# A change to a kernel

A Trainium2 kernel in raw Bass. Each change is traced through the code before it is run; then its result is given, and at the end why.

## The inputs

From the reference program:

~~~python
kernel_name = 'mk_conv_preact_d2_conv_nchw384_ee4bc8'
~~~

The reference program's inputs, by name, type and shape:

~~~text
x: float32 [16, 384, 32, 32]
L0_conv_qkv_w: float32 [1152, 384]
L0_conv_proj_w: float32 [384, 384]
L0_conv_proj_b: float32 [384]
L1_conv_Wf: float32 [384, 384]
L1_conv_bf: float32 [384]
L1_conv_Wv: float32 [384, 384]
L1_conv_bv: float32 [384]
L1_conv_Wp: float32 [384, 384]
L1_conv_bp: float32 [384]
L1_conv_sim_alpha: float32 [1]
L1_conv_sim_beta: float32 [1]
~~~

## The kernel

This version passes the check below. Parts that the changes do not touch are left out, as marked.

~~~python
from contextlib import ExitStack
import concourse.bass as bass
from concourse import mybir
P = 128
C, KC = 384, 3
N = 1024
HEADS0, DH0 = 12, 32
GROUPS, HPG = 3, 4
HEADS1, DH1 = 8, 48
QUADS, QT = 4, 256
CENT = 16
HM = HEADS1 * CENT
STEPS = 16
SCALE0 = float(DH0) ** -0.5
GN_GROUPS, GN_EPS = 32, 1e-5
NORM_EPS2 = 1e-24
VW = C + 1
# ... lines 18 to 21 left out
def work_items():
    at = [[] for _ in range(GROUPS * STEPS + 1)]
    spread = [0, 0, 4, 5, 4, 6, 4, 5, 4, 5, 4, 5, 4, 5, 4, 5]
    last = [0, 0, 2, 3, 2, 3, 2, 3, 2, 3, 2, 3, 2, 3, 2, 0]
    for g in range(GROUPS):
# ... lines 27 to 36 left out
        if g < GROUPS - 1:
            at[(g + 1) * STEPS + 1].append(("nm", 1))
    at[9].append(("gs1", 0))
    at[12].append(("gs2", 0))
# ... lines 41 to 53 stand in the diff
            + [("nm", 1)] + [("qk1", c) for c in range(8)])
PRE_N = len(PRE_WORK)
assert WORK_N % 2 == 0 and PRE_N % 2 == 0
def layer1_items():
# ... lines 58 to 83 stand in the diff
L1_N = len(L1)
L1_D = sum(w == "D" for _, _, _, w in L1)
L1_A = L1_N - L1_D
def freed_before(n):
    bank = L1[n][2]
    for m in range(n - 1, -1, -1):
        if L1[m][2] == bank:
# ... lines 91 to 96 stand in the diff
    f32, f32r = mybir.dt.float32, mybir.dt.float32r
    ALU, ACT, AX = mybir.AluOpType, mybir.ActivationFunctionType, mybir.AxisListType
    ctx = ExitStack()
    with ctx:
        def sb(name, shape, dt=f32):
            return ctx.enter_context(nc.sbuf_tensor(name, shape, dt))
# ... lines 103 to 105 left out
        ident = cst[:, C_ID:C_ID + P]
        grp_avg = cst[:, C_GA:C_GA + 96].rearrange("p (k g) -> p k g", k=KC)
        mask_hm = cst[:, C_BD:C_BD + C]
        mask_d = cst[:, C_MD:C_MD + 24].rearrange("p (k h) -> p k h", k=KC)
        sel_q = cst[0:64, C_SEL:C_SEL + 512].rearrange("p (q n) -> p q n", q=QUADS)
        grp_back = cst[64:96, C_SEL:C_SEL + C].rearrange("p (k c) -> p k c", k=KC)
        gcr = cst[96:97, C_SEL:C_SEL + 512]
        first_w = cst[:, C_W16:C_W16 + CENT]
        ones = cst[:, C_ONE:C_ONE + P]
# ... lines 115 to 122 left out
        bfb = sb("bfb", [64, C])
# ... lines 124 to 126 left out
        xs = sb("xs", [P, 2, KC, N])
# ... lines 128 to 130 left out
        ks = sb("ks", [P, 2, HPG, N], f32r)
        vt0 = sb("vt0", [P, 8, C])
        arena = sb("arena", [P, 8192])
        prob = arena[:, 0:6144].rearrange("p (r n) -> p r n", r=6)
        psums = arena[:, 6144:8192].rearrange("p (r n) -> p r n", r=2)
        xn1 = arena[:, 0:3072].rearrange("p (k q n) -> p k q n", k=KC, q=QUADS)
        vt1 = arena[:, 3072:3072 + 8 * VW].rearrange("p (t n) -> p t n", t=8)
        pool1 = arena[:, 3072:3840].rearrange("p (k n) -> p k n", k=KC)
        gmat = arena[:, 6152:6152 + 1536].rearrange("p (k n) -> p k n", k=KC)
# ... lines 140 to 168 stand in the diff
        mxs = sb("mxs", [P, 16])
        mw = sb("mw", [P, 16])
        rs = sb("rs", [P, 1])
        bank = [ctx.enter_context(nc.psum_tensor(f"bank{i}", [P, 2 if i in (0, 2) else 1, 512], f32))
# ... lines 173 to 175 left out
        obank, dbank = bank[4][:, 0, :], bank[5][:, 0, :]
        lb = {0: bank[0][:, 0, :], 1: bank[0][:, 1, :], 2: bank[1][:, 0, :], 3: bank[1][:, 1, :],
              6: obank, 7: dbank}
        const_in = sem("const_in")
# ... lines 180 to 182 left out
        exp_done = sem("exp_done")
        pv_done = sem("pv_done")
        sum_done = sem("sum_done")
        den_done = sem("den_done")
        o_copied = sem("o_copied")
        den_copied = sem("den_copied")
# ... lines 189 to 195 left out
        nm_ready = sem("nm_ready")
        nm_in = sem("nm_in")
        mv_ready = sem("mv_ready")
        var_ready = sem("var_ready")
        rstd_ready = sem("rstd_ready")
        gb_ready = sem("gb_ready")
        sc_ready = sem("sc_ready")
# ... lines 203 to 205 left out
        l_act = sem("l_act")
# ... lines 207 to 209 left out
        cnorm_ready = sem("cnorm_ready")
        crn_ready = sem("crn_ready")
        cen_ready = sem("cen_ready")
        bd_ready = sem("bd_ready")
        sq_used = sem("sq_used")
# ... lines 215 to 226 left out
        def quad_view(ap, q):
            f1, f2 = divmod(q, 2)
# ... lines 229 to 231 left out
        def _(sp):
            def stack(n, buf):
                for h in range(HPG):
# ... lines 235 to 237 left out
                    for row, src in ((0, k_hi), (32, k_hi), (64, k_lo)):
                        sp.dma_start(ks[row:row + 32, buf, h, :].bitcast(f32), src).then_inc(stack_in[h], 16)
                    for row, src in ((0, q_hi), (32, q_lo), (64, q_hi)):
                        sp.dma_start(qs[row:row + 32, buf, :, h, :].bitcast(f32),
                                     src.rearrange("p (a n) -> p a n", a=2)).then_inc(stack_in[h], 16)
# ... lines 243 to 249 stand in the diff
            for t, src in ((wqkv, qkv_t), (wproj, proj_t), (wf, wf_t), (wfn, wf_n), (wv, wv_t), (wp, wp_t)):
                sp.dma_start(t[:, :, :], src.rearrange("(k p) n -> p k n", p=P)).then_inc(const_in, 16)
            for k in range(KC):
                sp.dma_start(xs[:, 1, k, :], x[1, k * P:k * P + P, :]).then_inc(x_in, 16)
            for t, src in ((pb_c, proj_b), (bp_c, bp), (bf_c, bf)):
# ... lines 255 to 261 stand in the diff
            stack(0, 0)
            for half in range(2):
                sp.wait_ge(nm_ready, half + 1)
                maxima(0, half)
            sp.wait_ge(qk_lo, 16)
# ... lines 267 to 271 left out
                    def count(per, n):
                        return it * (2 * per) + (j * per + n)
# ... lines 274 to 293 left out
        def _(pe):
            mm = nc.tensor.matmul
# ... lines 296 to 317 left out
                return last
            def max_rows(out):
# ... lines 320 to 326 stand in the diff
                pe.wait_ge(work_free, i + 1)
                if kind == "gs1":
# ... lines 329 to 347 left out
            with pe.Fori(0, PAIRS) as it:
                for j in range(2):
                    def count(per, n):
                        return it * (2 * per) + (j * per + n)
# ... lines 352 to 354 left out
                    def fill(g, kind, a):
# ... lines 356 to 372 left out
                            pe.wait_ge(mv_ready, count(2, 2))
                            group_stats(out).then_inc(work_ready, 1)
# ... lines 375 to 381 stand in the diff
                        items = list(WORK[S]) if S < len(WORK) else []
                        def work_item():
                            if items:
                                fill(g, *items.pop(0))
                        for p in range(2):
                            if S < GROUPS * STEPS:
                                t = 2 * S + p
                                if kb == 0 and p == 0:
                                    pe.wait_ge(nm_in, count(6 * 32, 32 * (2 * g + half + 1)))
                                pe.wait_ge(exp_done, count(96, t + 1))
# ... lines 392 to 398 left out
                        if 1 <= S <= GROUPS * STEPS:
# ... lines 400 to 403 left out
                            pe.wait_ge(exp_done, count(96, 2 * T + 4))
                            for h in range(HPG):
                                r = slice(32 * h, 32 * h + 32)
                                last = mm(obank[r, :], vt0[:, tkb, tg * P + 32 * h:tg * P + 32 * h + 32],
                                          prob[:, (2 * T + h // 2) % 6, (h % 2) * 512:(h % 2) * 512 + 512],
                                          start=(tkb == 0), stop=(tkb == 7))
# ... lines 410 to 430 stand in the diff
                            pe.wait_ge(l_act, count(L1_A, 1 + freed))
                        elif before == "D":
                            pe.wait_ge(l_dve, count(L1_D, 1 + freed))
                        if kind == "proj":
# ... lines 435 to 437 left out
                            if a == 3:
                                pe.wait_ge(den_copied, count(6, 1 + 6))
# ... lines 440 to 456 left out
                        elif kind in ("f", "v"):
# ... lines 458 to 460 left out
                            w = wf if kind == "f" else wv
                            for k in range(KC):
# ... lines 463 to 469 stand in the diff
                                last = mm(out[:, 64 * k:64 * k + 64], cen[:, k * P:k * P + P], ident[0:64, 0:64],
                                          start=True, stop=True)
                        elif kind == "gc":
                            pe.wait_ge(bd_ready, count(1, 1))
# ... lines 474 to 478 left out
                        elif kind == "num":
                            if a == 0:
                                pe.wait_ge(l_act, count(L1_A, 1 + act_items("G", 2)))
                                pe.wait_ge(l_dve, count(L1_D, 1 + sum(w == "D" for _, _, _, w in L1[:L1_AT["gc", 0] + 1])))
# ... lines 483 to 513 left out
        def _(act):
# ... lines 515 to 520 left out
            act.sem_inc(l_act, 1)
            act.wait_ge(sc_ready, 1)
            for k in range(KC):
                norm0(0, k).then_inc(xn_ready, 1)
            for i, (kind, a) in enumerate(PRE_WORK):
                if kind in ("qk", "qk1"):
# ... lines 527 to 530 left out
                    nc.scalar.activation(qkn[:, a // 4, 0, (a % 4) * 256:(a % 4) * 256 + 256], work[i % 2][:, 0:256],
                                         ACT.Copy).then_inc(qk_hi, 1)
            with act.Fori(0, PAIRS) as it:
                for j in range(2):
                    def count(per, n):
# ... lines 536 to 542 stand in the diff
                        g, s = divmod(S, STEPS)
                        if S < GROUPS * STEPS:
                            for p in range(2):
# ... lines 546 to 552 stand in the diff
                                    H = S // 8 - 1
                                    act.wait_ge(pv_done, count(48, 3 + 8 * (H + 1)))
                                    nc.scalar.activation(ao[:, H // 2, (H % 2) * 512:(H % 2) * 512 + 512], obank,
                                                         ACT.Copy).then_inc(o_copied, 1)
                                if p == 0 and S % 8 == 2 and S > 8:
                                    copy_denominators(S // 8 - 1)
# ... lines 559 to 565 stand in the diff
                                    for h in range(HPG):
                                        act.wait_ge(stack_in[h], count(3 * 96, 96 * (g + 2)))
                                act.wait_ge(work_ready, count(WORK_N, PRE_N + done + 1))
                                nc.scalar.activation(qkn[:, a // 4, 0, (a % 4) * 256:(a % 4) * 256 + 256],
                                                     work[done % 2][:, 0:256], ACT.Copy).then_inc(qk_hi, 1)
# ... lines 571 to 573 left out
                        if S in (17, 18, 19):
                            if S == 17:
                                act.wait_ge(sc_ready, count(2, 2))
                                act.wait_ge(work_ready, count(WORK_N, PRE_N + qk_end + 1))
                            norm0(1 - j, S - 17).then_inc(xn_ready, 1)
                    def item(kind, a):
                        n = L1_AT[kind, a]
                        act.wait_ge(l_ready, count(L1_N, n + 1))
                        return lb[L1[n][2]]
# ... lines 583 to 588 stand in the diff
                        for k in range(KC):
                            src = xs[:, j, k, 512 * f1:512 * f1 + 512].rearrange("p (y f x) -> p f y x", y=16, f=2)
                            dst = xn1[:, k, 2 * f1:2 * f1 + 2, :].rearrange("p f (y x) -> p f y x", y=16)
# ... lines 592 to 619 stand in the diff
            linked = [0]
            base = [0]
            def link(ins):
                linked[0] += 1
                ins.then_inc(chain, 1)
                dve.wait_ge(chain, base[0] + linked[0])
            def channel_stats(slot, k, half):
                v.bn_stats(st6[:, k, half, :], xs[:, slot, k, half * 512:half * 512 + 512])
            def channel_moments():
                for k in range(KC):
                    last = v.bn_aggr(mv[:, k, :], st6[:, k, :, :])
                link(last)
                link(v.tensor_tensor(mxs[:, 0:KC], mv[:, :, 0], mv[:, :, 0], ALU.mult))
                v.tensor_tensor(mv[:, :, 1], mv[:, :, 1], mxs[:, 0:KC], ALU.add).then_inc(mv_ready, 1)
            G = slice(64, 96)
            g_scale, g_shift, g_mean, g_sq, g_var = (gst[G, i:i + 1] for i in range(5))
            def group_variance():
                link(v.scalar_tensor_tensor(out=g_var, in0=g_mean, scalar=g_mean, in1=g_sq, op0=ALU.mult, op1=ALU.subtract))
                v.tensor_scalar(g_var, g_var, -1.0, GN_EPS, ALU.mult, ALU.add).then_inc(var_ready, 1)
            def group_shift():
                v.scalar_tensor_tensor(out=g_shift, in0=g_mean, scalar=-1.0, in1=g_scale,
                                       op0=ALU.mult, op1=ALU.mult).then_inc(gb_ready, 1)
            def max_item(m, out):
                i = m // 2 % 16
                v.tensor_reduce(mx[:, m // 32, i, m % 2:m % 2 + 1], out, AX.X, ALU.max).then_inc(work_free, 1)
# ... lines 645 to 652 stand in the diff
            dve.sem_inc(work_free, 2)
            dve.sem_inc(sq_used, 2)
# ... lines 655 to 663 stand in the diff
                for half in range(2):
                    last = v.bn_stats(st6[:, k, half, :], xs[:, 0, k, half * 512:half * 512 + 512])
            link(last)
            channel_moments()
            for i, (kind, a) in enumerate(PRE_WORK):
# ... lines 669 to 675 left out
                elif kind == "nm":
                    dve.wait_ge(work_ready, i + 1)
                    dve.wait_ge(nm_in, 32 * a)
# ... lines 679 to 704 left out
            with dve.Fori(0, PAIRS) as it:
                base[0] = it * CHAIN_PAIR
                for j in range(2):
                    def count(per, n):
                        return it * (2 * per) + (j * per + n)
# ... lines 710 to 741 left out
                    def late(kind, a=0):
                        for what, m in LATE_WORK.get((kind, a), ()):
                            use(3 if what == "nm" else 2, what, m)
                    def denominators_part(H, i):
                        if i == 0:
                            dve.wait_ge(den_copied, count(6, 1 + H + 1))
                        r = rden[:, i * P:i * P + P]
                        ins = v.reciprocal(r, r)
                        if i == 3:
                            link(ins)
                            o = ao[:, H // 2, (H % 2) * 512:(H % 2) * 512 + 512]
                            v.tensor_tensor(o, o, rden[:, :], ALU.mult).then_inc(ao_done, 1)
                    for S in range(GROUPS * STEPS + 1):
# ... lines 755 to 761 left out
                        if S == 11:
                            dve.wait_ge(rstd_ready, count(2, 2))
                            group_shift()
                        for kind, a in WORK[S]:
                            use(g, kind, a)
                        if S == 5:
# ... lines 768 to 777 stand in the diff
                        assert sum(w == "D" for _, _, _, w in L1[:n]) == freed[0], (kind, a)
                        dve.wait_ge(l_ready, count(L1_N, n + 1))
                        return lb[L1[n][2]]
                    def read(ins, then=False):
                        freed[0] += 1
                        ins.then_inc(l_dve, 1)
                        if then:
                            dve.wait_ge(l_dve, count(L1_D, 1 + freed[0]))
                    for i in range(6):
                        oc, half = divmod(i, 2)
                        o = xs[:, j, oc, half * 512:half * 512 + 512]
                        read(v.scalar_tensor_tensor(out=o, in0=item("proj", i), scalar=pb_c[:, oc:oc + 1], in1=o,
                                                    op0=ALU.add, op1=ALU.add), then=True)
                        last = v.bn_stats(st6[:, oc, half, :], o)
# ... lines 792 to 860 stand in the diff
                        return ap.unsqueeze(2).to_broadcast((P, 2 * HEADS1, CENT))
                    def cosines(q):
                        dve.wait_ge(rn_ready, count(QUADS, q + 1))
                        read(v.tensor_tensor(hmview(cosb), hmview(item("num", q)[:, 0:QT]),
                                             over_centres(rn[:, 2 * q:2 * q + 2, :].rearrange("p t h -> p (t h)")), ALU.mult), then=True)
                        dve.sem_inc(cos_ready, 1)
                    def sigmoids(q):
                        dve.wait_ge(sexp_ready, count(QUADS, q + 1))
                        link(v.tensor_scalar(cosb, cosb, 1.0, None, ALU.add))
                        link(v.reciprocal(sig, cosb))
                    def only_first_largest(q):
                        link(v.tensor_reduce(mxs[:, :], hmview(sig), AX.X, ALU.max))
                        link(v.tensor_tensor(hmview(eq), hmview(sig), over_centres(mxs[:, :]), ALU.is_equal))
                        link(v.tensor_tensor(hmview(wgt), hmview(eq),
                                             first_w.unsqueeze(1).to_broadcast((P, 2 * HEADS1, CENT)), ALU.mult))
                        link(v.tensor_reduce(mw[:, :], hmview(wgt), AX.X, ALU.max))
                        link(v.tensor_tensor(hmview(eq), hmview(wgt), over_centres(mw[:, :]), ALU.is_equal))
                        if q >= 2:
                            dve.wait_ge(l_ready, count(L1_N, L1_AT["sT", q - 2] + 1))
                        v.tensor_tensor(simm[:, q % 2, :], eq, sig, ALU.mult).then_inc(sim_ready, 1)
                    def aggregates(q):
                        out = item("agg", q)
                        link(v.reciprocal(rs[:, :], out[:, C:VW]))
                        read(v.scalar_tensor_tensor(out=agg, in0=out[:, 0:C], scalar=rs[:, :], in1=mask_hm,
                                                    op0=ALU.mult, op1=ALU.mult), then=True)
                        v.tensor_tensor(agg, agg, bvm[:, :], ALU.add).then_inc(agg_ready, 1)
                    def outputs(q):
                        for kind, ocs in (("outa", (0, 1)), ("outb", (2,))):
                            out = item(kind, q)
                            for e, oc in enumerate(ocs):
                                o = quad_view(xs[:, j, oc, :], q)
                                ins = v.scalar_tensor_tensor(out=o, in0=out[:, e * QT:e * QT + QT].rearrange("p (y x) -> p y x", y=16),
                                                             scalar=bp_c[:, oc:oc + 1], in1=o, op0=ALU.add, op1=ALU.add)
                            read(ins, then=(kind == "outb"))
# ... lines 895 to 936 stand in the diff
                    pool.wait_ge(cnorm_ready, count(1, 1))
                    nc.gpsimd.tensor_tensor(cn2[:, 1, :], cn2[:, 0, :], neg_half[0:64, :].to_broadcast((64, HEADS1)),
                                            ALU.pow).then_inc(crn_ready, 1)
                    for q in range(QUADS):
                        pool.wait_ge(norm_ready, count(QUADS, q + 1))
# ... lines 942 to 948 stand in the diff
    c = np.zeros((P, C_COLS), np.float32)
    c[:, C_ID:C_ID + P] = np.eye(P)
# ... lines 951 to 989 left out
~~~

## The check

Each version is built for the chip and then run in the instruction-level simulator with its race detector on. The run must end, and the outputs must be finite and agree with the reference within bounds. A version can fail by a data race, a semaphore race, a deadlock, NaN or inf, wrong values, a read of memory that it has not written, or a refusal by the build. The simulator fills memory that was never written with NaN and refuses most reads of bytes that still belong to an earlier tile.

## Change 1, to the kernel above

~~~diff
--- before.py
+++ after.py
@@ -41,13 +41,13 @@
     return at
 WORK = work_items()
 LATE_WORK, tile = {}, 32
-for after, n in ((("vp", 0), 2), (("vp", 1), 2), (("vp", 2), 2), (("vp", 3), 2), (("vp", 4), 2), (("proj", 0), 1),
-                 (("proj", 1), 1), (("proj", 2), 1), (("proj", 3), 1), (("proj", 4), 1), (("proj", 5), 1),
-                 (("gs1", 0), 4), (("vp", 6), 2), (("gs2", 0), 5), (("vc", 0), 5)):
+for after, n in ((("vp", 0), 2), (("vp", 1), 2), (("vp", 2), 2), (("proj", 0), 1), (("proj", 1), 1), (("proj", 2), 1),
+                 (("proj", 3), 1), (("proj", 4), 1), (("proj", 5), 1), (("gs1", 0), 2), (("gs2", 0), 2), (("f", 0), 2),
+                 (("v", 0), 2), (("vc", 0), 2), (("f", 1), 2), (("v", 1), 2), (("f", 2), 2), (("v", 2), 2), (("f", 3), 2)):
     LATE_WORK[after] = [("max", tile + i) for i in range(n)]
     tile += n
 assert tile == 64
-LATE_WORK["f", 1] = [("nm", 1)]
+LATE_WORK["f", 5] = [("nm", 1)]
 WORK_N = sum(map(len, WORK)) + sum(map(len, LATE_WORK.values()))
 PRE_WORK = ([("gs1", 0), ("gs2", 0)] + [("qk", c) for c in range(8)] + [("v", t) for t in range(8)]
             + [("max", m) for m in range(32)] + [("nm", 0)] + [("max", m) for m in range(32, 64)]
@@ -58,26 +58,18 @@
     out = [("vp", i, 2 + i % 2, "A") for i in range(5)]
     out += [("proj", i, (0, 1, 6, 7, 0, 1)[i], "D") for i in range(6)]
     out += [("gs1", 0, 6, "D"), ("vp", 5, 3, "A"), ("vp", 6, 2, "A"), ("gs2", 0, 7, "D"), ("vp", 7, 3, "A")]
-    out += [("cen", 0, 6, "D"), ("vc", 0, 7, "A")]
-    for t in range(8):
-        out += [("f", t, t % 2, "A"), ("v", t, 6 + t % 2, "D")]
-        if t == 2:
-            out += [("cenT", 0, 2, "D")]
-        if t == 4:
-            out += [("gc", 0, 3, "D")]
-        if t in (5, 6, 7):
-            out += [("G", t - 5, 2 + (t - 5) % 2, "A")]
-    out += [("num", 0, 0, "D"), ("num", 1, 1, "D"), ("agg", 0, 2, "D"), ("sT", 0, 6, "A")]
-    for q in range(QUADS):
-        out += [("aT", q, 6 + q % 2, "A")]
-        if q + 2 < QUADS:
-            out += [("num", q + 2, q % 2, "D")]
-        out += [("MT", q, 2 + q % 2, "A")]
-        if q + 1 < QUADS:
-            out += [("agg", q + 1, 2 + (q + 1) % 2, "D")]
-        out += [("outa", q, 0, "D"), ("outb", q, 1, "D")]
-        if q + 1 < QUADS:
-            out += [("sT", q + 1, 6 + (q + 1) % 2, "A")]
+    order = ("f0 v0 cen0/2D vc0/3A f1 v1 cenT0/2D f2 v2 gc0/3D G0/2A f3 v3 G1/3A G2/2A num0/3D f4 v4 agg0/2D sT0/3A num1/2D f5 v5 "
+             "aT0/3A f6 v6 MT0/2A agg1/3D outa0/1D outb0/7D num2/2D f7 v7 sT1/3A aT1/1A MT1/2A agg2/3D outa1/7D "
+             "outb1/0D num3/1D sT2/6A aT2/2A MT2/3A agg3/7D outa2/0D outb2/1D sT3/6A aT3/2A MT3/3A outa3/7D outb3/0D")
+    for name in order.split():
+        name, _, place = name.partition("/")
+        kind, i = name[:-1], int(name[-1])
+        if kind == "f":
+            out += [(kind, i, i % 2, "A")]
+        elif kind == "v":
+            out += [(kind, i, 6 + i % 2, "D")]
+        else:
+            out += [(kind, i, int(place[0]), place[1])]
     return out
 L1 = layer1_items()
 L1_AT = {(k, i): n for n, (k, i, _, _) in enumerate(L1)}
@@ -91,6 +83,9 @@
             who = L1[m][3]
             return who, sum(w == who for _, _, _, w in L1[:m + 1])
     return None, 0
+def sums(step, pair):
+    quad, i = divmod(step, 4)
+    return 6 * quad + 2 * (max(i, 1) - 1) + pair + 1
 def act_items(kind, i):
     return sum(w == "A" for _, _, _, w in L1[:L1_AT[kind, i] + 1])
 def conv_kernel(nc, samples, x, qkv_t, proj_t, proj_b, wf_t, wf_n, bf, wv_t, bv, wp_t, bp, alpha, beta, consts, y):
@@ -140,29 +135,29 @@
         ao = sb("ao", [P, KC, N])
         aof = ao[:, :, :].rearrange("p k n -> p (k n)")
         bdc = aof[:, 0:1536].rearrange("p (k n) -> p k n", k=KC)
+        pxn = aof[:, 0:KC * 64].rearrange("p (k n) -> p k n", k=KC)
         sig = aof[:, 0:256]
         eq = aof[:, 256:512]
         wgt = aof[:, 512:768]
         cosb = aof[:, 768:1024]
         simm = aof[:, 1024:1536].rearrange("p (b n) -> p b n", b=2)
         sq = aof[:, 1536:2304].rearrange("p (b n) -> p b n", b=2)
-        agg = aof[:, 1536:1920]
-        aggt = aof[:, 1920:2304].rearrange("p (k n) -> p k n", k=KC)
+        agg = arena[:, 7688:7688 + C]
         cen = aof[0:64, 2304:2688]
         csq = aof[0:64, 2688:3072]
         mts = aof[:, 2304:2688]
         simt = aof[:, 2688:2944]
         vcx = sb("vcx", [64, VW])
         rden = sb("rden", [P, 512])
+        aggt = rden[:, 0:C].rearrange("p (k n) -> p k n", k=KC)
         mx = sb("mx", [P, 2, 16, 2])
         nmx = sb("nmx", [P, 16])
-        nmp = sb("nmp", [16, 2, P], f32r)
+        nmp = sb("nmp", [P, KC, P], f32r)
         st6 = sb("st6", [P, KC, 2, 6])
         mv = sb("mv", [P, KC, 2])
         gst = sb("gst", [P, 8])
         sc0 = sb("sc0", [P, KC, 2])
         sc1 = sb("sc1", [P, KC, 2])
-        pxn = sb("pxn", [P, KC, 64])
         cn2 = sb("cn2", [64, 2, HEADS1])
         nsq = sb("nsq", [P, 8, HEADS1])
         rn = sb("rn", [P, 8, HEADS1])
@@ -243,7 +238,7 @@
             def maxima(buf, half):
                 for part in range(2):
                     dst = qs[96 + part:97 + part, buf, half, :, :].bitcast(f32).rearrange("o h n -> o (h n)")
-                    sp.dma_start(dst, nmp[:, part, :].bitcast(f32)).then_inc(nm_in, 16)
+                    sp.dma_start(dst, nmp[0:16, part, :].bitcast(f32)).then_inc(nm_in, 16)
             for k in range(KC):
                 sp.dma_start(xs[:, 0, k, :], x[0, k * P:k * P + P, :]).then_inc(x_in, 16)
             sp.dma_start(cst[:, :], consts).then_inc(const_in, 16)
@@ -255,7 +250,8 @@
                 for k in range(KC):
                     sp.dma_start(t[:, k:k + 1], src[k * P:k * P + P].rearrange("(p o) -> p o", o=1)).then_inc(const_in, 16)
             sp.dma_start(bvm[:, :], bv.rearrange("(o c) -> o c", o=1).to_broadcast((P, C))).then_inc(const_in, 16)
-            sp.dma_start(bfb[:, :], bf.rearrange("(o c) -> o c", o=1).to_broadcast((64, C))).then_inc(const_in, 16)
+            for dst, rows in ((bfb[:, :], 64), (aof[96:99, 0:C], 3)):
+                sp.dma_start(dst, bf.rearrange("(o c) -> o c", o=1).to_broadcast((rows, C))).then_inc(const_in, 16)
             sp.dma_start(nalpha, alpha.rearrange("(o c) -> o c", o=1).to_broadcast((P, 1))).then_inc(const_in, 16)
             sp.dma_start(nbeta, beta.rearrange("(o c) -> o c", o=1).to_broadcast((P, 1))).then_inc(const_in, 16)
             sp.wait_ge(qk_lo, 8)
@@ -320,7 +316,7 @@
                 return nc.tensor.transpose(out[0:16, 0:P], nmx[:, :], ident)
             pe.sem_inc(pv_done, 3)
             pe.sem_inc(den_done, 1)
-            pe.wait_ge(const_in, 16 * 20)
+            pe.wait_ge(const_in, 16 * 21)
             pe.wait_ge(const_done, 1)
             for i, (kind, a) in enumerate(PRE_WORK):
                 out = work[i % 2]
@@ -375,7 +371,17 @@
                         else:
                             pe.wait_ge(gb_ready, count(2, 2))
                             group_back(out).then_inc(work_ready, 1)
-                    for S in range(GROUPS * STEPS + 4):
+                    def denominators(d):
+                        if d % 2 == 0:
+                            pe.wait_ge(den_copied, count(6, 1 + d // 2))
+                        pe.wait_ge(sum_done, count(72, 6 + 6 * (d + 1)))
+                        for h in range(HPG):
+                            r = slice(32 * h, 32 * h + 32)
+                            last = mm(dbank[r, :], ones[:, 0:32],
+                                      psums[:, h // 2, (h % 2) * 512:(h % 2) * 512 + 512],
+                                      start=(d % 2 == 0), stop=(d % 2 == 1))
+                        last.then_inc(den_done, 1)
+                    for S in range(GROUPS * STEPS + 1):
                         g, s = divmod(S, STEPS)
                         half, kb = divmod(s, 8)
                         u = 3 * j + g
@@ -410,21 +416,14 @@
                             last.then_inc(pv_done, 1)
                         work_item()
                         work_item()
-                        if S >= 3 and S % 2 == 1 and (S - 3) // 2 < 24:
-                            d = (S - 3) // 2
-                            if d % 4 == 0:
-                                pe.wait_ge(den_copied, count(6, 1 + d // 4))
-                            pe.wait_ge(sum_done, count(48, 2 * d + 6))
-                            for h in range(HPG):
-                                r = slice(32 * h, 32 * h + 32)
-                                last = mm(dbank[r, :], ones[:, 0:32],
-                                          psums[:, h // 2, (h % 2) * 512:(h % 2) * 512 + 512],
-                                          start=(d % 4 == 0), stop=(d % 4 == 3))
-                            last.then_inc(den_done, 1)
+                        if S > 4 and S % 4 == 1:
+                            denominators((S - 5) // 4)
                         while len(items) > 0:
                             work_item()
                     pe.wait_ge(exp_done, count(96, 98))
                     for n, (kind, a, bk, who) in enumerate(L1):
+                        if (kind, a) == ("vp", 2):
+                            denominators(11)
                         out = lb[bk]
                         before, freed = freed_before(n)
                         if before == "A":
@@ -463,7 +462,7 @@
                                 last = mm(out[:, 0:C], xn1[:, k, q, hf * P:hf * P + P], w[:, k, :],
                                           start=(k == 0), stop=(kind == "v" and k == KC - 1))
                             if kind == "f":
-                                last = mm(out[:, 0:C], ones[0:1, :], bfb[0:1, :], start=False, stop=True)
+                                last = mm(out[:, 0:C], ks[96:99, 0, 0, 0:P], nmp[96:99, :, :].rearrange("p k n -> p (k n)"), start=False, stop=True)
                         elif kind == "cenT":
                             pe.wait_ge(cen_ready, count(1, 1))
                             for k in range(KC):
@@ -536,7 +535,7 @@
                         return it * (2 * per) + (j * per + n)
                     done = 0
                     def copy_denominators(H):
-                        act.wait_ge(den_done, count(24, 1 + 4 * H + 4))
+                        act.wait_ge(den_done, count(12, 1 + 2 * H + 2))
                         act.wait_ge(ao_done, count(6, 1 + H))
                         nc.scalar.activation(rden[:, :], dbank, ACT.Copy).then_inc(den_copied, 1)
                     for S in range(GROUPS * STEPS + 1):
@@ -546,7 +545,7 @@
                                 t = 2 * S + p
                                 act.wait_ge(score_ready, count(96, t + 1))
                                 act.wait_ge(pv_done, count(48, S + 1))
-                                act.wait_ge(sum_done, count(48, 2 * ((S - 3) // 2) + p + 5))
+                                act.wait_ge(sum_done, count(72, 6 + sums(S - 3, p)))
                                 nc.scalar.activation(prob[:, t % 6, :], score[p][:, :, :].rearrange("p e n -> p (e n)"),
                                                      ACT.Exp, scale=SCALE0).then_inc(exp_done, 1)
                                 if p == 0 and S % 8 == 1 and S > 8:
@@ -559,7 +558,6 @@
                         else:
                             act.wait_ge(pv_done, count(48, 3 + 48))
                             nc.scalar.activation(ao[:, 2, 512:1024], obank, ACT.Copy).then_inc(o_copied, 1)
-                            copy_denominators(5)
                         for kind, a in WORK[S]:
                             if kind == "qk":
                                 if a == 0:
@@ -583,6 +581,8 @@
                     def value_copy(a):
                         nc.scalar.activation(vt0[:, a, :], item("vp", a)[:, 0:C], ACT.Copy).then_inc(l_act, 1)
                     for a in range(7):
+                        if a == 2:
+                            copy_denominators(5)
                         value_copy(a)
                     act.wait_ge(sc_ready, count(2, 3))
                     for f1 in range(2):
@@ -592,28 +592,28 @@
                             last = nc.scalar.activation(dst, src, ACT.Identity, bias=sc1[:, k, 1:2], scale=sc1[:, k, 0:1])
                         last.then_inc(xn1_ready, 1)
                     value_copy(7)
-                    nc.scalar.activation(vcx[:, 0:C], item("vc", 0)[0:64, 0:C], ACT.Copy).then_inc(l_act, 1)
-                    for t in range(8):
-                        out = item("f", t)
-                        act.wait_ge(sq_used, count(8, t + 1))
-                        nc.scalar.activation(sq[:, t % 2, :], out[:, 0:C], ACT.Square).then_inc(l_act, 1)
-                        if t in (5, 6, 7):
-                            nc.scalar.activation(gmat[:, t - 5, :], item("G", t - 5), ACT.Copy).then_inc(l_act, 1)
                     def sim_exp(q):
                         act.wait_ge(cos_ready, count(QUADS, q + 1))
                         nc.scalar.activation(cosb, cosb, ACT.Exp, bias=nbeta, scale=nalpha).then_inc(sexp_ready, 1)
-                    def sim_t(q):
-                        nc.scalar.activation(simt, item("sT", q)[:, 0:QT], ACT.Copy).then_inc(l_act, 1)
-                    sim_exp(0)
-                    sim_exp(1)
-                    sim_t(0)
-                    for q in range(QUADS):
-                        nc.scalar.activation(aggt.rearrange("p k n -> p (k n)"), item("aT", q)[:, 0:C], ACT.Copy).then_inc(l_act, 1)
-                        if q + 2 < QUADS:
-                            sim_exp(q + 2)
-                        nc.scalar.activation(mts, item("MT", q)[:, 0:C], ACT.Copy).then_inc(l_act, 1)
-                        if q + 1 < QUADS:
-                            sim_t(q + 1)
+                    exps = {("f", 4): 0, ("f", 5): 1, ("f", 7): 2, ("sT", 2): 3}
+                    for kind, a, _, who in L1[L1_AT["f", 0]:]:
+                        if (kind, a) in exps:
+                            sim_exp(exps[kind, a])
+                        if who == "A":
+                            out = item(kind, a)
+                            if kind == "f":
+                                act.wait_ge(sq_used, count(8, a + 1))
+                                nc.scalar.activation(sq[:, a % 2, :], out[:, 0:C], ACT.Square).then_inc(l_act, 1)
+                            elif kind == "vc":
+                                nc.scalar.activation(vcx[:, 0:C], out[0:64, 0:C], ACT.Copy).then_inc(l_act, 1)
+                            elif kind == "G":
+                                nc.scalar.activation(gmat[:, a, :], out, ACT.Copy).then_inc(l_act, 1)
+                            elif kind == "sT":
+                                nc.scalar.activation(simt, out[:, 0:QT], ACT.Copy).then_inc(l_act, 1)
+                            elif kind == "aT":
+                                nc.scalar.activation(aggt.rearrange("p k n -> p (k n)"), out[:, 0:C], ACT.Copy).then_inc(l_act, 1)
+                            else:
+                                nc.scalar.activation(mts, out[:, 0:C], ACT.Copy).then_inc(l_act, 1)
         @block.vector
         def _(dve):
             v = nc.vector
@@ -645,8 +645,8 @@
             def negated_maxima(half):
                 v.tensor_reduce(nmx[:, :], mx[:, half, :, :], AX.X, ALU.max, negate=True).then_inc(negmax, 1)
             def maxima_parts(out):
-                link(v.tensor_copy(nmp[:, 0, :], out[0:16, 0:P]))
-                v.tensor_tensor(nmp[:, 1, :], out[0:16, 0:P], nmp[:, 0, :].bitcast(f32), ALU.subtract).then_inc(nm_ready, 1)
+                link(v.tensor_copy(nmp[0:16, 0, :], out[0:16, 0:P]))
+                v.tensor_tensor(nmp[0:16, 1, :], out[0:16, 0:P], nmp[0:16, 0, :].bitcast(f32), ALU.subtract).then_inc(nm_ready, 1)
             def low_part(a, out):
                 r = slice((a % 4) * 256, (a % 4) * 256 + 256)
                 v.tensor_tensor(qkn[:, a // 4, 1, r], out[:, 0:256], qkn[:, a // 4, 0, r].bitcast(f32), ALU.subtract).then_inc(qk_lo, 1)
@@ -655,9 +655,21 @@
             dve.sem_inc(ao_done, 1)
             dve.sem_inc(l_dve, 1)
             for b in range(2):
-                v.memset(ks[96:98, b, :, :].bitcast(f32), 1.0)
-            dve.wait_ge(const_in, 16 * 20)
+                v.memset(ks[96:99, b, :, :].bitcast(f32), 1.0)
+            dve.wait_ge(const_in, 16 * 21)
             link(v.tensor_scalar(cols[:, 9:11], cols[:, 9:11], -1.0, None, ALU.mult))
+            R = slice(96, 99)
+            part = [aof[R, (i + 1) * C:(i + 2) * C].bitcast(f32r) for i in range(3)]
+            whole, rest, total = (aof[R, i * C:(i + 1) * C] for i in (0, 4, 5))
+            link(v.tensor_copy(part[0], whole))
+            link(v.tensor_tensor(rest, whole, part[0].bitcast(f32), ALU.subtract))
+            link(v.tensor_copy(part[1], rest))
+            link(v.tensor_tensor(part[2], rest, part[1].bitcast(f32), ALU.subtract))
+            link(v.tensor_scalar(total, part[0].bitcast(f32), ident[R, 96:97], None, ALU.mult))
+            link(v.scalar_tensor_tensor(out=total, in0=part[1].bitcast(f32), scalar=ident[R, 97:98], in1=total,
+                                        op0=ALU.mult, op1=ALU.add))
+            link(v.scalar_tensor_tensor(out=nmp[R, :, :].rearrange("p k n -> p (k n)"), in0=part[2].bitcast(f32), scalar=ident[R, 98:99],
+                                        in1=total, op0=ALU.mult, op1=ALU.add))
             v.tensor_tensor(bvm[:, :], bvm[:, :], mask_hm, ALU.mult).then_inc(const_done, 1)
             dve.wait_ge(x_in, 16 * KC)
             for k in range(KC):
@@ -768,10 +780,15 @@
                             channel_moments()
                         if S > 10 and 3 <= S % 8 <= 6:
                             denominators_part(S // 8 - 1, S % 8 - 3)
-                    for i in range(4):
-                        late("vp", i)
-                        denominators_part(5, i)
+                    late("vp", 0)
+                    late("vp", 1)
+                    late("vp", 2)
+                    denominators_part(5, 0)
+                    late("vp", 3)
+                    denominators_part(5, 1)
                     late("vp", 4)
+                    denominators_part(5, 2)
+                    denominators_part(5, 3)
                     freed = [0]
                     def item(kind, a=0):
                         n = L1_AT[kind, a]
@@ -792,69 +809,75 @@
                         if i < 5:
                             late("proj", i)
                     link(last)
-                    for k in range(KC):
-                        last = v.tensor_reduce(pool1[:, k, :], xs[:, j, k, :].rearrange("p (n i) -> p n i", i=4), AX.X, ALU.add)
-                    link(last)
+                    v.memset(vcx[:, C:VW], 1.0)
+                    channel_moments()
+                    def pool_rows(k):
+                        return v.tensor_reduce(pool1[:, k, :], xs[:, j, k, :].rearrange("p (n i) -> p n i", i=4), AX.X, ALU.add)
+                    late("proj", 5)
+                    read(v.tensor_copy(gst[G, 2:4], item("gs1")[G, 0:2]), then=True)
+                    group_variance()
+                    pool_rows(0)
+                    dve.wait_ge(rstd_ready, count(2, 3))
+                    group_shift()
+                    late("gs1")
+                    pool_rows(1)
+                    read(v.tensor_copy(sc1[:, :, :].rearrange("p k n -> p (k n)"), item("gs2")[:, 0:6]), then=True)
+                    dve.sem_inc(sc_ready, 1)
+                    late("gs2")
+                    link(pool_rows(2))
                     for k in range(KC):
                         for f1 in range(2):
                             src = pool1[:, k, 128 * f1:128 * f1 + 128].rearrange("p (w i f h) -> p f w h i", w=4, i=4, f=2)
                             dst = pxn[:, k, 32 * f1:32 * f1 + 32].rearrange("p (f w h) -> p f w h", f=2, w=4)
                             last = v.tensor_reduce(dst, src, AX.X, ALU.add)
                     link(last)
-                    v.tensor_scalar(pxn[:, :, :], pxn[:, :, :], 1.0 / 16, None, ALU.mult)
-                    channel_moments()
-                    late("proj", 5)
-                    read(v.tensor_copy(gst[G, 2:4], item("gs1")[G, 0:2]), then=True)
-                    group_variance()
-                    late("gs1")
-                    dve.wait_ge(rstd_ready, count(2, 3))
-                    group_shift()
-                    late("vp", 6)
-                    read(v.tensor_copy(sc1[:, :, :].rearrange("p k n -> p (k n)"), item("gs2")[:, 0:6]), then=True)
-                    dve.sem_inc(sc_ready, 1)
+                    link(v.tensor_scalar(pxn[:, :, :], pxn[:, :, :], 1.0 / 16, None, ALU.mult))
                     for k in range(KC):
                         last = v.tensor_scalar(pxn[:, k, :], pxn[:, k, :], sc1[:, k, 0:1], sc1[:, k, 1:2], ALU.mult, ALU.add)
                     last.then_inc(pxn_ready, 1)
-                    late("gs2")
                     v.memset(vt1[:, :, C:VW], 1.0)
-                    v.memset(vcx[:, C:VW], 1.0)
-                    read(v.tensor_tensor(cen, item("cen")[0:64, 0:C], bfb[:, :], ALU.add), then=True)
-                    link(v.tensor_tensor(csq, cen, cen, ALU.mult))
-                    link(v.tensor_reduce(cn2[:, 0, :], csq.rearrange("p (h d) -> p h d", h=HEADS1), AX.X, ALU.add))
-                    v.tensor_scalar(cn2[:, 0, :], cn2[:, 0, :], NORM_EPS2, None, ALU.max).then_inc(cnorm_ready, 1)
                     def tile_values(t):
                         read(v.tensor_copy(vt1[:, t, 0:C], item("v", t)[:, 0:C]))
                     def tile_norms(t):
                         dve.wait_ge(l_act, count(L1_A, 1 + act_items("f", t)))
                         v.tensor_reduce(nsq[:, t, :], sq[:, t % 2, :].rearrange("p (h d) -> p h d", h=HEADS1),
                                         AX.X, ALU.add).then_inc(sq_used, 1)
-                    late("vc")
-                    tile_values(0)
-                    dve.wait_ge(crn_ready, count(1, 1))
-                    v.tensor_tensor(cen.rearrange("p (h d) -> p h d", h=HEADS1), cen.rearrange("p (h d) -> p h d", h=HEADS1),
-                                    cn2[:, 1, :].unsqueeze(2).to_broadcast((64, HEADS1, DH1)), ALU.mult).then_inc(cen_ready, 1)
-                    tile_norms(0)
-                    for t in range(1, 8):
-                        if t == 1:
-                            late("f", 1)
+                    def tile(t):
+                        late("f", t)
                         tile_values(t)
                         tile_norms(t)
-                        if t == 2:
-                            out = item("cenT")
-                            for k in range(KC):
-                                ins = v.tensor_tensor(
-                                    bdc[:, k, :].rearrange("p (q h m) -> p q h m", q=QUADS, h=HEADS1),
-                                    out[:, 64 * k:64 * k + 64].rearrange("p (q m) -> p q m", q=QUADS).unsqueeze(2)
-                                       .to_broadcast((P, QUADS, HEADS1, CENT)),
-                                    mask_d[:, k, :].unsqueeze(1).unsqueeze(3).to_broadcast((P, QUADS, HEADS1, CENT)), ALU.mult)
-                            read(ins, then=True)
-                            dve.sem_inc(bd_ready, 1)
+                        late("v", t)
                         if t % 2:
                             dve.wait_ge(sq_used, count(8, 2 + t + 1))
                             v.tensor_scalar(nsq[:, t - 1:t + 1, :], nsq[:, t - 1:t + 1, :], NORM_EPS2, None,
                                             ALU.max).then_inc(norm_ready, 1)
-                        if t == 4:
-                            read(v.tensor_copy(gcr, item("gc")[96:97, :]))
+                    tile(0)
+                    read(v.tensor_tensor(cen, item("cen")[0:64, 0:C], bfb[:, :], ALU.add), then=True)
+                    link(v.tensor_tensor(csq, cen, cen, ALU.mult))
+                    link(v.tensor_reduce(cn2[:, 0, :], csq.rearrange("p (h d) -> p h d", h=HEADS1), AX.X, ALU.add))
+                    v.tensor_scalar(cn2[:, 0, :], cn2[:, 0, :], NORM_EPS2, None, ALU.max).then_inc(cnorm_ready, 1)
+                    late("vc")
+                    dve.wait_ge(crn_ready, count(1, 1))
+                    v.tensor_tensor(cen.rearrange("p (h d) -> p h d", h=HEADS1), cen.rearrange("p (h d) -> p h d", h=HEADS1),
+                                    cn2[:, 1, :].unsqueeze(2).to_broadcast((64, HEADS1, DH1)), ALU.mult).then_inc(cen_ready, 1)
+                    def first_tiles():
+                        for t in range(1, 4):
+                            tile(t)
+                            if t == 1:
+                                diagonal_centres()
+                            if t == 2:
+                                read(v.tensor_copy(gcr, item("gc")[96:97, :]))
+                    def diagonal_centres():
+                        out = item("cenT")
+                        for k in range(KC):
+                            ins = v.tensor_tensor(
+                                bdc[:, k, :].rearrange("p (q h m) -> p q h m", q=QUADS, h=HEADS1),
+                                out[:, 64 * k:64 * k + 64].rearrange("p (q m) -> p q m", q=QUADS).unsqueeze(2)
+                                   .to_broadcast((P, QUADS, HEADS1, CENT)),
+                                mask_d[:, k, :].unsqueeze(1).unsqueeze(3).to_broadcast((P, QUADS, HEADS1, CENT)), ALU.mult)
+                        read(ins, then=True)
+                        dve.sem_inc(bd_ready, 1)
+                    first_tiles()
                     def hmview(ap):
                         return ap.rearrange("p (t m) -> p t m", m=CENT)
                     def over_centres(ap):
@@ -895,42 +918,60 @@
                         dve.sem_inc(y_ready, 1)
                     cosines(0)
                     sigmoids(0)
+                    only_first_largest(0)
+                    tile(4)
+                    aggregates(0)
                     cosines(1)
-                    only_first_largest(0)
-                    aggregates(0)
-                    for q in range(QUADS):
-                        if q + 1 < QUADS:
-                            sigmoids(q + 1)
-                            if q + 2 < QUADS:
-                                cosines(q + 2)
-                            only_first_largest(q + 1)
-                            aggregates(q + 1)
-                        outputs(q)
+                    sigmoids(1)
+                    only_first_largest(1)
+                    tile(5)
+                    tile(6)
+                    aggregates(1)
+                    outputs(0)
+                    cosines(2)
+                    sigmoids(2)
+                    only_first_largest(2)
+                    tile(7)
+                    aggregates(2)
+                    outputs(1)
+                    cosines(3)
+                    sigmoids(3)
+                    only_first_largest(3)
+                    aggregates(3)
+                    outputs(2)
+                    outputs(3)
                 assert linked[0] == pre_links + CHAIN_PAIR, (linked[0], pre_links)
         @block.gpsimd
         def _(pool):
-            pool.sem_inc(sum_done, 4)
-            pool.wait_ge(const_in, 16 * 20)
+            pool.sem_inc(sum_done, 6)
+            pool.wait_ge(const_in, 16 * 21)
             pool.wait_ge(var_ready, 1)
             nc.gpsimd.tensor_tensor(gst[64:96, 0:1], gst[64:96, 4:5], neg_half[64:96, :], ALU.pow).then_inc(rstd_ready, 1)
             with pool.Fori(0, PAIRS) as it:
                 for j in range(2):
                     def count(per, n):
                         return it * (2 * per) + (j * per + n)
-                    for d in range(24):
+                    for S in range(GROUPS * STEPS):
+                        if S % 4 == 0:
+                            continue
                         for p in range(2):
-                            pool.wait_ge(exp_done, count(96, 2 + 4 * d + 2 + p + 1))
-                            pool.wait_ge(den_done, count(24, 1 + d))
-                            nc.gpsimd.tensor_tensor(psums[:, p, :], prob[:, (4 * d + p) % 6, :],
-                                                    prob[:, (4 * d + 2 + p) % 6, :], ALU.add).then_inc(sum_done, 1)
-                        if d == 4:
+                            pool.wait_ge(exp_done, count(96, 2 + 2 * S + p + 1))
+                            if S % 4 == 1:
+                                pool.wait_ge(den_done, count(12, 1 + S // 4))
+                                so_far = prob[:, (2 * S - 2 + p) % 6, :]
+                            else:
+                                pool.wait_ge(sum_done, count(72, 6 + sums(S - 1, p)))
+                                so_far = psums[:, p, :]
+                            nc.gpsimd.tensor_tensor(psums[:, p, :], so_far, prob[:, (2 * S + p) % 6, :],
+                                                    ALU.add).then_inc(sum_done, 1)
+                        if S == 9:
                             pool.wait_ge(var_ready, count(2, 2))
-                            pool.wait_ge(sum_done, count(48, 2 * d + 6))
+                            pool.wait_ge(sum_done, count(72, 6 + sums(S, 1)))
                             nc.gpsimd.tensor_tensor(gst[64:96, 0:1], gst[64:96, 4:5], neg_half[64:96, :],
                                                     ALU.pow).then_inc(rstd_ready, 1)
                             pool.wait_ge(rstd_ready, count(2, 2))
                     pool.wait_ge(var_ready, count(2, 3))
-                    pool.wait_ge(sum_done, count(48, 52))
+                    pool.wait_ge(sum_done, count(72, 6 + 72))
                     nc.gpsimd.tensor_tensor(gst[64:96, 0:1], gst[64:96, 4:5], neg_half[64:96, :],
                                             ALU.pow).then_inc(rstd_ready, 1)
                     pool.wait_ge(rstd_ready, count(2, 3))
@@ -942,7 +983,7 @@
                         nc.gpsimd.tensor_tensor(rn[:, 2 * q:2 * q + 2, :].rearrange("p t h -> p (t h)"),
                                                 nsq[:, 2 * q:2 * q + 2, :].rearrange("p t h -> p (t h)"),
                                                 neg_half.to_broadcast((P, 2 * HEADS1)), ALU.pow).then_inc(rn_ready, 1)
-CHAIN_PAIR = 112
+CHAIN_PAIR = 114
 SAMPLES = 16
 def constants():
     import numpy as np
~~~

### Trace

1. Hunks in order.
- `LATE_WORK` spreads 32 late maxima over other items and moves `nm` to `("f", 5)`.
- `layer1_items` becomes one interleaved order string over banks 0-3, 6 and 7.
- `sums(step, pair)` is new.
- `pxn` moves into `aof`, `agg` into `arena`, `aggt` into `rden`; `nmp` grows to `[P, KC, P]`.
- SP sends `nmp[0:16]` and a second copy of `bf` into `aof[96:99]`; `const_in` goes from 20 to 21.
- PE denominators go from 24 calls to 12; the `f` bias uses `ks[96:99]` and `nmp[96:99]`.
- ACT gets new `sum_done` and `den_done` counts, a later `copy_denominators(5)`, and a loop over `L1`.
- DVE splits the bias into three parts and moves tile, pooling and quad work. Pool sums over four steps. `CHAIN_PAIR` becomes 114.

2. Late work. Counts: vp 6, proj 6, gs1 2, gs2 2, f0/v0/vc0 6, f1/v1/f2/v2/f3 10, total 32, so `tile == 64` holds. PE fills in `L1` order. DVE calls `late` for vp0-4, proj0-5, gs1, gs2, f0, v0, vc, f1, v1, f2, v2, f3, then f5: the same order. Maximum 63 is consumed in `tile(3)`, before `nm` after f5.

3. Pool sums. `sums(1,0)=1`, `sums(1,1)=2`, `sums(2,0)=3`, `sums(3,1)=6`, `sums(5,0)=7`, `sums(47,1)=72`: this is Pool's issue order, on top of the initial 6. ACT at S=0..2 asks 1+p, 3+p, 5+p, all met at first. At S=3 it overwrites slots 0 and 1 (t=6,7) and asks 7+p, the step-1 sum, which reads step 0 as `so_far`. At S=4 it again asks 7+p, for step 1's own slots. In the second sample S=0 asks 72+1+p=73+p, which is step 45, the last user of slots 0 and 1. In-place `psums` reads wait on `sums(S - 1, p)`, so Pool's own read-after-write is on a semaphore.

4. Denominators. `denominators(d)` runs at S=4d+5 (5, ..., 45) for d=0..10, and d=11 before vp2. It waits for 6+6(d+1). Pool at S=5 overwrites `psums` only after `den_done` 2, that is d=0; at S=45 after 12, d=10; in the next sample at S=1 after 13, d=11. Even d starts the group and odd d stops it, each head on its own 32-partition quadrant. ACT's copy H waits 1+2H+2. d=10 waits `den_copied` 6, given by the initial one and copies 0..4, the last at S=42.

5. Can this cycle? ACT at S=15 needs the step-13 sum, which needs `den_done` 4 from d=2 at PE S=13. That needs sums through step 11 and copy 0 from ACT S=10. All lie earlier. Pool's stop at S=9 waits on its own count 14 = `sums(9, 1)`, and on `var_ready`, which the old d=4 stop also needed at step 9. At the end ACT copies vp0 and vp1, then the denominators; PE issues d=11 after vp1 and before vp2. DVE has `late` vp0..2 before part 0. No cycle.

6. `L1` order on DVE, against the assertion in `item`. List D: v0 cen v1 cenT v2 gc v3 num0 v4 agg0 num1 v5 v6 agg1 outa0 outb0 num2 v7 agg2 outa1 outb1 num3 agg3 outa2 outb2 outa3 outb3. The DVE calls give exactly this. ACT iterates the list itself from f0, and vp7 precedes it.

7. Cross waits in the interleaving. `sim_exp(0)` before f4 needs `cosines(0)`, after `tile(3)`: f3 is earlier on ACT. `sim_exp(1)` before f5 needs num1, in bank 2, freed by `aggregates(0)`, after `tile(4)`: f4 and sT0 precede f5 on ACT. `sim_exp(2)` before f7 needs num2 after `outputs(0)`, and MT0 and agg1 precede; f7 takes bank 1 once outa0 is read. `sim_exp(3)` before sT2 needs num3 and `tile(7)`, earlier. `rn_ready` for q comes from tile 2q+1: tiles 1, 3, 5, 7 precede `cosines` 0..3. `sq_used` for f5 asks 6 = initial 2 plus norms 0..3; for f7, 8, norms 0..5. It flows.

8. The unseen waits of `agg` (lines 483 to 513 left out): by the quad-sized `simm` it would use tiles 2q and 2q+1. These are copied before `sim_ready` for q: 0,1 before q=0; 4,5 before q=2; 6 before q=3, and 7 too. A wait for v7 at a=0 would hang, but no printed line shows one. The start-of-sample bank waits are likewise left out.

9. Aliases. `pxn` at `aof` 0:192 is written after `item("proj", 5)`, and PE completes matmuls in order, so `ao` has been read. `bdc` overwrites it after cenT, behind cen and vc. `cosb` follows num0, behind G2. `simt` and `mts`: sT1 and MT1 follow outb0; sT2, sT3 follow outb1, outb2. `aggt` in `rden`: the last divide precedes proj, and aT1 follows MT0. `agg` at 7688:8072 starts where `gmat` ends (6152+1536=7688), inside old `psums`; DVE passed `den_copied` 7, after d=11. Next sample's Pool write follows `exp_done`, behind PE's aT3. `agg` q+1 is written after agg(q+1) is ready, behind aT(q). `sq` no longer shares with `agg`, which the interleaving needs.

10. `pool1` and `vt1` overlap: `v.memset(vt1...)` follows the linked reductions of `pool1`, so no stale order. `pool_rows` reads `xs` after `then=True` reads; the 1/16 scaling is now linked before its rereading. That is one more link per sample: 112 + 2 = 114, as set.

11. The bias. Does anyone write the three rows? The DMA fills `aof[96:99, 0:C]`, waited as 21 (1+6+9+5). DVE builds three f32r parts by link; `ident[96,96]`, `[97,97]`, `[98,98]` select one part per row, so rows sum to `bf`. `const_done` follows the last link, and PE waits for it. `ks[96:99]` is 1.0; stacking DMAs write rows 0-95 only, and `maxima_parts` writes `nmp` rows 0:16 only. Both operands are f32r, K=3 at partition 96, N=384, within one bank. The previous bias also used a short row tile at the end of the chain. Sizes: `nmp` +512 bytes, `pxn` -768 bytes.

12. ACT's opening (lines 515 to 520) is left out; its printed first wait is `sc_ready`, which stands behind PE and DVE waits of 21.

13. No fault was found in the printed lines. The riskiest new access is the reuse of a `prob` slot at step 4q+3, closed by `max(i, 1)` in `sums`; next is the `agg` tile order, closed by the `tile` calls before `sim_ready`. The forecast is a pass, with doubt left for the unseen waits around `agg` and the start of a sample.

Verdict before the run: it passes the check (chance of passing: 80 in 100).

### Result

The version passed the check.

## Why change 1 passed

A near version was refused by the build:

~~~text
AssertionError: ran out of SBUF while allocating tensor rn (dt.float32[128, 8, 8]); need 256B, have 32B (base=229312, top=229344)
  line 1028, in kernel: conv_kernel(nc, samples, *args, y)
  line 163, in conv_kernel: rn = sb("rn", [P, 8, HEADS1])
  line 97, in sb: return ctx.enter_context(nc.sbuf_tensor(name, shape, dt))
~~~

From that version to this one:

~~~diff
--- before.py
+++ after.py
@@ -136,4 +136,5 @@
         aof = ao[:, :, :].rearrange("p k n -> p (k n)")
         bdc = aof[:, 0:1536].rearrange("p (k n) -> p k n", k=KC)
+        pxn = aof[:, 0:KC * 64].rearrange("p (k n) -> p k n", k=KC)
         sig = aof[:, 0:256]
         eq = aof[:, 256:512]
@@ -158,5 +159,4 @@
         sc0 = sb("sc0", [P, KC, 2])
         sc1 = sb("sc1", [P, KC, 2])
-        pxn = sb("pxn", [P, KC, 64])
         cn2 = sb("cn2", [64, 2, HEADS1])
         nsq = sb("nsq", [P, 8, HEADS1])
@@ -810,4 +810,5 @@
                             late("proj", i)
                     link(last)
+                    v.memset(vcx[:, C:VW], 1.0)
                     channel_moments()
                     def pool_rows(k):
@@ -836,5 +837,4 @@
                     last.then_inc(pxn_ready, 1)
                     v.memset(vt1[:, :, C:VW], 1.0)
-                    v.memset(vcx[:, C:VW], 1.0)
                     def tile_values(t):
                         read(v.tensor_copy(vt1[:, t, 0:C], item("v", t)[:, 0:C]))
~~~

SBUF space could break most easily. The change widens `nmp` from `[16, 2, P]` to `[P, KC, P]`: 1024 to 1536 bytes per partition, 512 more.

The near version kept `pxn = sb("pxn", [P, KC, 64])`, 768 bytes, allocated shortly before `rn`. Its message reads `need 256B, have 32B (base=229312, top=229344)`.

Without the 512 bytes, `rn` would have started at 228800, and `rn`, `mxs`, `mw` and `rs` (256+64+64+4 = 388 bytes, padding aside) would have ended at 229188. So the growth caused the refusal. Making `pxn` a view of `aof` takes 768 bytes away: `rn` starts at 228544 and the four end at 228932. The limit is the message's; the sizes are the code's.

The alias is sound in time. `pxn` is written only after `item("gs2")`, whose matmul PE issues after `("proj", 5)`; the Trainium skill's TensorE page says matmuls complete in program order, so the projection's reads of `ao` are over. `bdc`, on the same columns, is written after `item("cenT")`, behind `cen0` and `vc0` in `order`. Which matmuls read `pxn` is left out.

The trace in hindsight. Step 9 decided the lifetime side: it placed `pxn` after `proj` and ahead of `bdc`. Step 11 gave the right sizes, `nmp` +512 and `pxn` -768, a net fall of 256 bytes from a version that passed, but left it there and did not see that without the move the kernel would not fit; step 13 named `prob` reuse as the riskiest place instead. Step 8 rests on left-out lines for the waits of `agg`, and leaves out tiles 2 and 3 for q=1, which `first_tiles()` copies before `cosines(0)`. Step 12 also rests on left-out lines. The pass settles both doubts for the simulator; a chip was not run.

To carry over. When a change widens one SBUF tensor and turns another into a view of an existing one, net the bytes against the last version that fitted, then check that every reader of the old contents has finished before the view is first written.
